# A change to a kernel

A Trainium2 kernel in raw Bass. Each change is traced through the code before it is run; then its result is given, and at the end why.

## The inputs

From the reference program:

~~~python
kernel_name = 'mk_dlrm_tower_d1_rec_r8_5e5980'
~~~

The reference program's inputs, by name, type and shape:

~~~text
r_dense_features: float32 [2048, 128]
ids: int32 [2048, 26]
tbl_0: float32 [1000, 128]
tbl_1: float32 [1250, 128]
tbl_2: float32 [12500, 128]
tbl_3: float32 [125000, 128]
tbl_4: float32 [1000, 128]
tbl_5: float32 [1000, 128]
tbl_6: float32 [12500, 128]
tbl_7: float32 [1250, 128]
tbl_8: float32 [1000, 128]
tbl_9: float32 [12500, 128]
tbl_10: float32 [12500, 128]
tbl_11: float32 [12500, 128]
tbl_12: float32 [1250, 128]
tbl_13: float32 [1000, 128]
tbl_14: float32 [12500, 128]
tbl_15: float32 [1250, 128]
tbl_16: float32 [12500, 128]
tbl_17: float32 [1000, 128]
tbl_18: float32 [12500, 128]
tbl_19: float32 [1250, 128]
tbl_20: float32 [1250, 128]
tbl_21: float32 [1250, 128]
tbl_22: float32 [1250, 128]
tbl_23: float32 [1000, 128]
tbl_24: float32 [1250, 128]
tbl_25: float32 [1000, 128]
W_top1: float32 [607, 512]
b_top1: float32 [512]
W_top2: float32 [512, 256]
b_top2: float32 [256]
W_top3: float32 [256, 1]
~~~

## The kernel

This version passes the check below.

~~~python
from contextlib import ExitStack
import concourse.bass as bass
from concourse import mybir
P = 128
ALU = mybir.AluOpType
ACT = mybir.ActivationFunctionType
F32 = mybir.dt.float32
I32 = mybir.dt.int32
U32 = mybir.dt.uint32
F32R = mybir.dt.float32r
VECTORS = 27
SPREAD = (1, 5, 6, 9, 14, 18, 24, 26, 2)
ORDER = [f for f in range(VECTORS) if f not in SPREAD] + list(SPREAD)
def dlrm_tower(nc, dense, ids, ids_by_item, tables, w1, w1_laid, b1, w2, b2, w3, out):
    B, D = dense.shape
    F = len(tables)
    N = F + 1
    H1, H2 = w1.shape[1], w2.shape[1]
    M1, M2 = H1 // P, H2 // P
    PAIRS = N * (N - 1) // 2
    R = 2 * P
    ROUNDS = B // R
    assert D == P and B % (2 * R) == 0 and w1.shape[0] == 2 * D + PAIRS and N == VECTORS
    PASSES = ROUNDS // 2
    Q = 4
    UNITS = 2
    QS = P // (UNITS * Q)
    COLS = 15
    JG = -(-COLS // Q)
    count = [min(JG, COLS - g * JG) for g in range(Q)]
    SECOND = 14
    merged = [(max(1, g * JG), min(12, g * JG + JG - 1) - max(1, g * JG) + 1) for g in range(Q)]
    PER_UNIT = Q * Q
    NA = ND = UNITS * PER_UNIT
    U = UNITS * 2
    NP = 32
    PAIR = 2 * N
    SLOT = 64
    assert QS * SLOT == 2 * 512 and PAIR <= SLOT
    NR = N - len(SPREAD)
    groups = [list(range(a, min(a + 4, NR))) for a in range(0, NR, 4)]
    NG = len(groups)
    X = len(SPREAD)
    V = tables[SPREAD[0] - 1].shape[0]
    KP = 125
    KH = 4
    KT = [tables[f - 1].shape[0] // KP for f in SPREAD]
    T0 = [sum(KT[:n]) for n in range(X + 1)]
    LONG, SHORT = max(KT), min(KT)
    assert all(tables[f - 1].shape[0] == KP * KT[n] for n, f in enumerate(SPREAD))
    PARTS = [{8: ((0, 4), (4, 4)), 10: ((0, 3), (3, 3), (6, 2), (8, 2))}[kt] for kt in KT]
    H0 = [sum(len(p) for p in PARTS[:n]) for n in range(X + 1)]
    H = H0[X]
    RING = 4
    NB = 3
    assert X == 9 and NG == 5 and H % RING == 0 and X % NB == 0
    with ExitStack() as ctx:
        def sb(name, shape, dt=F32):
            return ctx.enter_context(nc.sbuf_tensor(name, shape, dt))
        def ps(name, shape):
            return ctx.enter_context(nc.psum_tensor(name, shape, F32))
        def sem(name):
            return ctx.enter_context(nc.semaphore(name))
        ident = sb("ident", [P, P])
        idx_sb = sb("idx_sb", [P, 4, NR - 1], I32)
        idx = [idx_sb[:, v] for v in range(4)]
        rows = [sb(f"rows{u}", [P, NR, D]) for u in range(2)]
        vecs = [sb(f"vecs{s}", [P, 2, P, NP]) for s in range(2)]
        inter = sb("inter", [P, JG, P])
        x_hi = sb("x_hi", [P, JG + 1, R], F32R)
        x_lo = sb("x_lo", [P, JG + 1, R], F32R)
        w_hi = sb("w_hi", [P, JG + 1, H1], F32R)
        w_lo = sb("w_lo", [P, JG + 1, H1], F32R)
        w2_sb = sb("w2_sb", [P, M1, H2])
        small = sb("small", [P, M1 + 2 * M2])
        b1_sb, b2_sb, w3_sb = small[:, 0:M1], small[:, M1:M1 + M2], small[:, M1 + M2:]
        h1_sb = sb("h1_sb", [P, M1, R])
        h2_sb = h1_sb[:, 0:M2, :]
        w_dense1 = rows[1][:, NR - 8:NR - 4, :].rearrange("p s d -> p (s d)")
        w_dense2 = rows[1][:, NR - 4:NR, :].rearrange("p s d -> p (s d)")
        assert H1 == 4 * D
        ids_sb = sb("ids_sb", [P, NB, R], I32)
        y_wide = sb("y_wide", [P, 2 * R])
        y_sb = y_wide[0:1].rearrange("p (r n) -> p r n", r=2)
        unread = y_wide[64:P]
        row_of_i = [inter[:, n, 0:kt].bitcast(I32) for n, kt in enumerate((LONG, SHORT))]
        mask_i = inter[:, 2, 0:JG].bitcast(I32)
        mask_f = inter[:, 3, 0:JG]
        t_hi = sb("t_hi", [P, T0[X], D], F32R)
        t_lo = sb("t_lo", [P, T0[X], D], F32R)
        mask = sb("mask", [P, JG], I32)
        onehot = [sb(f"onehot{n}", [P, KH, R], F32R) for n in range(RING)]
        W_PIECES = ((0, 2), (4, 5), (2, 4))
        FIRST_W, DENSE_W, LAST_W = range(X, X + 3)
        PIECES = [0, 1, 2, 3, 4, 5, DENSE_W, *range(6, X), FIRST_W, LAST_W]
        N_PIECES = X + len(W_PIECES)
        SIZE = SHORT * D
        assert 8 * SIZE <= 2 * P * NP and SIZE == 2 * H1 == M1 * R and sorted(PIECES) == list(range(N_PIECES))
        def split_count(n):
            return PIECES.index(n) + 1
        def piece(n, hi):
            if n < X:
                return (t_hi if hi else t_lo)[0:KP, T0[n]:T0[n + 1]].rearrange("p t d -> p (t d)")
            a, b = W_PIECES[n - X]
            return (w_hi if hi else w_lo)[:, a:b, :].rearrange("p j n -> p (j n)")
        def staged_piece(n):
            if n < X:
                at = (n if n < 8 else (n - 8) * 2) * SIZE
                return vecs[1][:].rearrange("p t b n -> p (t b n)")[0:KP, at:at + KT[n] * D]
            if n == DENSE_W:
                return w_dense1
            return h1_sb[:].rearrange("p m r -> p (m r)")
        vec_ps = [ps(f"vec_ps{k}", [P, 512]) for k in range(2)]
        dots_ps = ps("dots_ps", [P, QS, SLOT])
        row_ps = ps("row_ps", [P, 512])
        row_of = {LONG: row_ps[:, 0:LONG], SHORT: row_ps[:, LONG:LONG + SHORT]}
        fetch_ps = ps("fetch_ps", [P, 512])[:, 0:R]
        mlp_ps = [ps(f"mlp_ps{m}", [P, 512])[:, 0:R] for m in range(2)]
        ident_set = sem("ident_set")
        ident_made = sem("ident_made")
        rows_counted = sem("rows_counted")
        rows_cast = sem("rows_cast")
        ids_in = [sem(f"ids_in{n}") for n in range(NB)]
        mask_begun = sem("mask_begun")
        mask_steps = sem("mask_steps")
        staged = [sem(f"staged{n}") for n in range(N_PIECES)]
        hi_made = sem("hi_made")
        lo_made = sem("lo_made")
        pads_zero = sem("pads_zero")
        dense_w_in = sem("dense_w_in")
        mlp_w_in = sem("mlp_w_in")
        dense_w_sum = sem("dense_w_sum")
        x_hi_made = sem("x_hi_made")
        x_lo_made = sem("x_lo_made")
        idx_in = [sem(f"idx_in{v}") for v in range(4)]
        dense_in = [sem(f"dense_in{u}") for u in range(2)]
        gathered = [[sem(f"gathered{u}_{k}") for k in range(NG)] for u in range(2)]
        tiles_begun = sem("tiles_begun")
        weights_left = sem("weights_left")
        pauses_begun = sem("pauses_begun")
        pauses_made = sem("pauses_made")
        transposed = sem("transposed")
        vecs_by_act = sem("vecs_by_act")
        vecs_by_dve = sem("vecs_by_dve")
        compared = sem("compared")
        onehot_used = sem("onehot_used")
        fetched = sem("fetched")
        dots_done = sem("dots_done")
        inter_by_act = sem("inter_by_act")
        inter_by_dve = sem("inter_by_dve")
        quadrants_begun = sem("quadrants_begun")
        h1_done = sem("h1_done")
        relu1_done = sem("relu1_done")
        h2_done = sem("h2_done")
        relu2_done = sem("relu2_done")
        y_done = sem("y_done")
        y_kept = sem("y_kept")
        y_free = sem("y_free")
        out_written = [sem(f"out_written{r}") for r in range(2)]
        def groups_of(tiles):
            return (tiles + 2) * NG
        def static(i):
            return isinstance(i, int)
        def items_made(i, r, k=0):
            return i * (2 * X) + (r + 1) * X + k
        def halves_made(i, r, k=0):
            return i * (2 * H) + (r + 1) * H + H0[k]
        def part_buffer(k, h):
            return onehot[(H0[k] + h) % RING]
        def ids_count(i, r, k):
            return i * (2 * (X // NB) * 16) + ((r + 1) * (X // NB) + k // NB + 1) * 16
        def passes(eng, step, last_step):
            step((0, 0), None)
            with eng.Fori(0, PASSES - 1) as i:
                step((i, 1), (i, 0))
                step((i + 1, 0), (i, 1))
            last_step(PASSES - 1)
        block = ctx.enter_context(nc.Block())
        @block.sync
        def _(sp):
            def load_idx(i, v):
                sp.dma_start(idx[v][:], ids[bass.ds(i * (4 * P) + v * P, P), :]).then_inc(idx_in[v], 16)
            def load_dense(i, v):
                u = v % 2
                sp.dma_start(rows[u][:, 0, :], dense[bass.ds(i * (4 * P) + v * P, P), :]).then_inc(dense_in[u], 16)
            def load_table(n):
                src = tables[SPREAD[n] - 1].rearrange("(p t) d -> p (t d)", t=KT[n])
                for a, b in ((0, 112), (112, KP)):
                    sp.dma_start(staged_piece(n)[a:b], src[a:b]).then_inc(staged[n], 16)
            def load_ids(i, r, k):
                r, k = r + k // X, k % X
                if not (static(i) and i == 0 and r == -1 and k < NB):
                    done = halves_made(i, r) + H0[k - NB + 1] if k >= NB else halves_made(i, r) - H + H0[X + k - NB + 1]
                    sp.wait_ge(compared, done)
                sp.dma_start(ids_sb[0:KP, k % NB, :],
                             ids_by_item[k:k + 1, bass.ds((i * 2 + r + 1) * R, R)].to_broadcast([KP, R])).then_inc(
                    ids_in[k % NB], 16)
            load_idx(0, 0)
            for k in range(NB):
                load_ids(0, -1, k)
            for n in range(8):
                load_table(n)
                if n < 2:
                    load_dense(0, n)
                    load_idx(0, n + 1)
            load_idx(0, 3)
            sp.dma_start(staged_piece(DENSE_W), w1_laid[:, 4 * H1:5 * H1]).then_inc(staged[DENSE_W], 16)
            sp.dma_start(w_dense2, w1[D + PAIRS:2 * D + PAIRS, :]).then_inc(dense_w_in, 16)
            sp.dma_start(staged_piece(FIRST_W), w1_laid[:, 0:2 * H1]).then_inc(staged[FIRST_W], 16)
            for k in range(NB, X + NB):
                load_ids(0, -1, k)
                for n in range(8, X):
                    if k == n - 3:
                        sp.wait_ge(lo_made, split_count((n - 8) * 2 + 1))
                        load_table(n)
            with nc.allow_non_contiguous_dma(reason="a few hundred numbers, once"):
                sp.dma_start(b1_sb, b1.rearrange("(m p) -> p m", p=P)).then_inc(mlp_w_in, 16)
                sp.dma_start(b2_sb, b2.rearrange("(m p) -> p m", p=P)).then_inc(mlp_w_in, 16)
                sp.dma_start(w3_sb, w3.rearrange("(m p) o -> p (m o)", p=P)).then_inc(mlp_w_in, 16)
            sp.dma_start(w2_sb[:], w2.rearrange("(m p) n -> p m n", p=P)).then_inc(mlp_w_in, 16)
            sp.wait_ge(lo_made, split_count(FIRST_W))
            sp.dma_start(staged_piece(LAST_W), w1_laid[:, 2 * H1:4 * H1]).then_inc(staged[LAST_W], 16)
            def refill(i, v):
                sp.wait_ge(transposed, i * (4 * NG) + groups_of(v + 1))
                load_dense(*((i, v + 2) if v < 2 else (i + 1, v - 2)))
                load_idx(i + 1, v)
            def write_y(i, r):
                sp.wait_ge(y_kept, i * 2 + r + 1)
                sp.dma_start(out[bass.ds((i * 2 + r) * R, R), :].rearrange("t o -> o t"), y_sb[:, r, :]).then_inc(
                    out_written[r], 16)
            def step(now, prev):
                i, r = now
                for k in range(NB, X + NB):
                    load_ids(i, r, k)
                    if k == 4:
                        refill(i, r * 2)
                    if k == 6:
                        refill(i, r * 2 + 1)
                if prev:
                    write_y(*prev)
            def last_step(i):
                write_y(i, 0)
                write_y(i, 1)
            for r in range(2):
                sp.sem_inc(out_written[r], 16)
            passes(sp, step, last_step)
            for r in range(2):
                sp.wait_ge(out_written[r], 16 + 16 * PASSES)
            for n in range(NB):
                sp.wait_ge(ids_in[n], 16 * (ROUNDS * (X // NB) + 1))
            for v in range(2):
                sp.wait_ge(idx_in[v], 16 * (PASSES + 1))
        @block.gpsimd
        def _(pool):
            PAUSES = NR - 1
            def pause(i, v, n):
                if static(i) and i == 0 and v == 0 and n == 0:
                    pool.wait_ge(ident_made, 1)
                else:
                    pool.wait_ge(pauses_made, i * (4 * PAUSES) + v * PAUSES + n)
                pool.sem_inc(pauses_begun, 1)
                pool.memset(unread, 0.0).then_inc(pauses_made, 1)
            def gather_tile(i, v, first):
                pool.wait_ge(idx_in[v], i * 16 + 16)
                pool.wait_ge(transposed, i * (4 * NG) + groups_of(v - 1))
                pool.sem_inc(tiles_begun, 1)
                for k, group in enumerate(groups):
                    for s in group:
                        if s == NR - 8 and first and v == 1:
                            pool.wait_ge(lo_made, split_count(DENSE_W))
                            pool.sem_inc(weights_left, 1)
                        if ORDER[s]:
                            f = ORDER[s]
                            nc.gpsimd.indirect_dma_start(
                                out=rows[v % 2][:, s, :], out_offset=None, in_=tables[f - 1][:, :],
                                in_offset=bass.IndirectOffsetOnAxis(ap=idx[v][:, s - 1:s].bitcast(U32), axis=0),
                            ).then_inc(gathered[v % 2][k], 16)
                            pause(i, v, s - 1)
            for n, kt in enumerate((LONG, SHORT)):
                pool.iota(row_of_i[n], pattern=[[1, kt]], base=0, channel_multiplier=kt).then_inc(rows_counted, 1)
            pool.iota(mask_i, pattern=[[-1, JG]], base=0, channel_multiplier=1).then_inc(mask_begun, 1)
            pool.memset(ident[:], 1.0).then_inc(ident_set, 1)
            pool.wait_ge(ident_set, 1)
            pool.affine_select(out=ident[:], in_=ident[:], compare_op=ALU.is_equal, fill=0.0, base=0,
                               pattern=[[-1, P]], channel_multiplier=1).then_inc(ident_made, 1)
            for v in range(4):
                gather_tile(0, v, True)
            with pool.Fori(0, PASSES - 1) as i:
                for v in range(4):
                    gather_tile(i + 1, v, False)
        @block.tensor
        def _(pe):
            def transpose_rows(i, v, ks):
                u = v % 2
                for k in ks:
                    group = groups[k]
                    kk = v * NG + k
                    n_gathers = len([s for s in group if ORDER[s]])
                    pe.wait_ge(gathered[u][k], i * (32 * n_gathers) + (v // 2 + 1) * 16 * n_gathers)
                    if k == 0:
                        pe.wait_ge(dense_in[u], i * 32 + (v // 2 + 1) * 16)
                    freed = vecs_by_dve if kk % 2 else vecs_by_act
                    pe.wait_ge(freed, i * (2 * NG) + kk // 2 + 1)
                    for n, s in enumerate(group):
                        last = pe.transpose(vec_ps[kk % 2][:, n * P:(n + 1) * P], rows[u][:, s, :], ident[:])
                    last.then_inc(transposed, 1)
            def dots(i, v, u):
                vs = vecs[v // 2][:, v % 2]
                first = static(i) and i == 0 and v == 0
                if u == 0:
                    end = (v + 1) * NG
                    pe.wait_ge(vecs_by_act, i * (2 * NG) + (end + 1) // 2 + 1)
                    pe.wait_ge(vecs_by_dve, i * (2 * NG) + end // 2 + 1)
                    if v % 2 == 0:
                        pe.wait_ge(fetched, items_made(i, v // 2))
                    if first:
                        pe.wait_ge(pads_zero, 2)
                if not (first and u == 0):
                    pe.wait_ge(inter_by_act, i * (4 * NA) + v * NA + u * PER_UNIT)
                    pe.wait_ge(inter_by_dve, i * (4 * ND) + v * ND + u * PER_UNIT)
                for h in range(2):
                    for n in range(QS):
                        b = u * UNITS * 2 * QS + h * 2 * QS + n * 2
                        last = pe.matmul(dots_ps[h * 64:h * 64 + 64, n, 0:PAIR],
                                         vs[:, b:b + 2, :].rearrange("p b f -> p (b f)"), vs[:, b:b + 2, 0:N],
                                         start=True, stop=True)
                    last.then_inc(dots_done, 1)
            def fetch(i, r, k):
                items, before = items_made(i, r, k), halves_made(i, r, k)
                for h, (a, n) in enumerate(PARTS[k]):
                    pe.wait_ge(compared, before + h + 1)
                    if h == 0 and not (static(items) and items == 0):
                        pe.wait_ge(fetched, items)
                    for t in range(a, a + n):
                        for part in (t_hi, t_lo):
                            last = pe.matmul(fetch_ps, part[0:KP, T0[k] + t, :], part_buffer(k, h)[0:KP, t - a, :],
                                             start=(t == 0 and part is t_hi),
                                             stop=(t == KT[k] - 1 and part is t_lo))
                    last.then_inc(onehot_used, 1)
            def layer1(i, r, *ms):
                parts = i * 8 + (r + 1) * 4
                for m in ms:
                    if m == 0:
                        pe.wait_ge(lo_made, N_PIECES)
                        pe.wait_ge(x_hi_made, parts)
                        if not (static(i) and i == 0 and r == 0):
                            pe.wait_ge(y_kept, i * 2 + r)
                    elif m >= 2:
                        pe.wait_ge(relu1_done, i * (2 * M1) + r * M1 + m - 1)
                    for at in range(3 * (JG + 1)):
                        if at < 2 * (JG + 1):
                            jj, w, x = at // 2, (w_hi, w_lo)[at % 2], x_hi
                        else:
                            jj, w, x = at - 2 * (JG + 1), w_hi, x_lo
                            if m == 0 and jj == 0:
                                pe.wait_ge(x_lo_made, parts)
                        last = pe.matmul(mlp_ps[m % 2], w[:, jj, m * P:(m + 1) * P], x[:, jj, :],
                                         start=(at == 0), stop=(at == 3 * (JG + 1) - 1))
                    last.then_inc(h1_done, 1)
            def layer2(i, r, m):
                if m == 0:
                    pe.wait_ge(mlp_w_in, 64)
                    pe.wait_ge(relu1_done, i * (2 * M1) + (r + 1) * M1)
                for k in range(M1):
                    last = pe.matmul(mlp_ps[m], w2_sb[:, k, m * P:(m + 1) * P], h1_sb[:, k, :],
                                     start=(k == 0), stop=(k == M1 - 1))
                last.then_inc(h2_done, 1)
            def layer3(i, r):
                pe.wait_ge(relu2_done, i * (2 * M2) + (r + 1) * M2)
                for k in range(M2):
                    last = pe.matmul(mlp_ps[0][0:1], w3_sb[:, k:k + 1], h2_sb[:, k, :],
                                     start=(k == 0), stop=(k == M2 - 1))
                last.then_inc(y_done, 1)
            pe.sem_inc(transposed, groups_of(0))
            def step(now, prev):
                i, r = now
                v = r * 2
                if prev:
                    transpose_rows(i, v, (0, 1))
                    fetch(i, r, 0)
                    transpose_rows(i, v, (2, 3, 4))
                    layer1(*prev, 0)
                else:
                    for k in range(X):
                        pe.wait_ge(lo_made, split_count(k))
                        fetch(0, -1, k)
                        if k == 4:
                            pe.wait_ge(ident_made, 1)
                        if 4 <= k < 9:
                            transpose_rows(i, v, (k - 4,))
                    fetch(i, r, 0)
                dots(i, v, 0)
                fetch(i, r, 1)
                if prev:
                    layer1(*prev, 1)
                    layer1(*prev, 2)
                else:
                    transpose_rows(i, v + 1, (0, 1))
                fetch(i, r, 2)
                dots(i, v, 1)
                if prev:
                    transpose_rows(i, v + 1, (0, 1))
                if prev:
                    layer1(*prev, 3)
                transpose_rows(i, v + 1, (2, 3, 4))
                fetch(i, r, 3)
                dots(i, v + 1, 0)
                fetch(i, r, 4)
                if prev:
                    layer2(*prev, 0)
                fetch(i, r, 5)
                dots(i, v + 1, 1)
                fetch(i, r, 6)
                if prev:
                    layer2(*prev, 1)
                fetch(i, r, 7)
                fetch(i, r, 8)
                if prev:
                    layer3(*prev)
            def last_step(i):
                transpose_rows(i, 2, range(NG))
                layer1(i, 0, 0)
                dots(i, 2, 0)
                layer1(i, 0, 1, 2)
                dots(i, 2, 1)
                transpose_rows(i, 3, (0, 1))
                layer1(i, 0, 3)
                transpose_rows(i, 3, (2,))
                layer2(i, 0, 0)
                layer2(i, 0, 1)
                transpose_rows(i, 3, (3, 4))
                dots(i, 3, 0)
                layer3(i, 0)
                dots(i, 3, 1)
                layer1(i, 1, *range(M1))
                layer2(i, 1, 0)
                layer2(i, 1, 1)
                layer3(i, 1)
            passes(pe, step, last_step)
        def copy_vecs(eng, copy, i, v, k, done):
            kk = v * NG + k
            a, n = groups[k][0], len(groups[k])
            eng.wait_ge(transposed, i * (4 * NG) + groups_of(0) + kk + 1)
            copy(vecs[v // 2][:, v % 2, :, a:a + n],
                 vec_ps[kk % 2][:, 0:n * P].rearrange("p (f b) -> p b f", f=n)).then_inc(done, 1)
        def products_of(q, a, n):
            o = q % 2 * N
            return dots_ps[q * 32:q * 32 + N, :, o + a:o + a + n].rearrange("p s j -> p j s")
        def inter_of(u, q, g, a, n):
            return inter[g * 32:g * 32 + N, a:a + n, u * (Q * QS) + q * QS:u * (Q * QS) + (q + 1) * QS]
        def in_turn(x):
            return x.rearrange("p (h s two) -> p h two s", two=2, s=QS)
        @block.scalar
        def _(act):
            def copy_fetched(i, r, *ks):
                for k in ks:
                    act.wait_ge(onehot_used, halves_made(i, r, k) + len(PARTS[k]))
                    nc.scalar.copy(vecs[(r + 1) % 2][:, :, :, NR + k],
                                   fetch_ps.rearrange("p (t b) -> p t b", t=2)).then_inc(fetched, 1)
            act.sem_inc(vecs_by_act, 1)
            def split(n):
                act.wait_ge(staged[n], 32 if n < X else 16)
                if n == DENSE_W:
                    act.wait_ge(dense_w_sum, 1)
                nc.scalar.copy(piece(n, True), staged_piece(n)).then_inc(hi_made, 1)
            def take_vectors(i, v, *ks):
                for k in ks:
                    assert (v * NG + k) % 2 == 0
                    copy_vecs(act, nc.scalar.copy, i, v, k, vecs_by_act)
            def take_products(i, v, u):
                if u == 0 and not (static(i) and i == 0 and v == 0):
                    act.wait_ge(x_lo_made, i * 8 + v * 2)
                for q in range(Q):
                    act.wait_ge(dots_done, i * (8 * UNITS) + v * 2 * UNITS + u * 2 + q // 2 + 1)
                    for g in range(Q):
                        nc.scalar.copy(inter_of(u, q, g, 0, count[g]),
                                       products_of(q, g * JG, count[g])).then_inc(inter_by_act, 1)
            def split_input(i, v):
                mine = slice((v % 2) * P, (v % 2 + 1) * P)
                nc.scalar.copy(x_hi[:, JG, mine].rearrange("p (h two s) -> p h two s", two=2, s=QS),
                               in_turn(vecs[v // 2][:, v % 2, :, 0])).then_inc(x_hi_made, 1)
                act.wait_ge(inter_by_act, i * (4 * NA) + (v + 1) * NA)
                act.wait_ge(inter_by_dve, i * (4 * ND) + (v + 1) * ND)
                nc.scalar.copy(x_hi[:, 0:JG, mine], inter[:]).then_inc(x_hi_made, 1)
            def rectify1(i, r, *ms):
                for m in ms:
                    if m == 0:
                        act.wait_ge(mlp_w_in, 64)
                    act.wait_ge(h1_done, i * (2 * M1) + r * M1 + m + 1)
                    nc.scalar.activation(h1_sb[:, m, :], mlp_ps[m % 2], ACT.Relu,
                                         bias=b1_sb[:, m:m + 1]).then_inc(relu1_done, 1)
            def rectify2(i, r, *ms):
                for m in ms:
                    act.wait_ge(h2_done, i * (2 * M2) + r * M2 + M2)
                    nc.scalar.activation(h2_sb[:, m, :], mlp_ps[m], ACT.Relu,
                                         bias=b2_sb[:, m:m + 1]).then_inc(relu2_done, 1)
            def step(now, prev):
                i, r = now
                v = r * 2
                if prev:
                    take_vectors(i, v, 0)
                    copy_fetched(i, r, 0)
                    take_vectors(i, v, 2, 4)
                    rectify1(*prev, 0)
                else:
                    for n in range(2):
                        split(n)
                    for n in range(X):
                        copy_fetched(0, -1, n)
                        if n + 2 < X:
                            if n + 2 == 6:
                                split(DENSE_W)
                            split(n + 2)
                        if n in (4, 6, 8):
                            take_vectors(i, v, n - 4)
                    split(FIRST_W)
                    copy_fetched(i, r, 0)
                    act.wait_ge(pads_zero, 1)
                take_products(i, v, 0)
                copy_fetched(i, r, 1)
                if prev:
                    rectify1(*prev, 1, 2)
                else:
                    take_vectors(i, v + 1, 1)
                copy_fetched(i, r, 2)
                take_products(i, v, 1)
                if prev:
                    take_vectors(i, v + 1, 1)
                else:
                    split(LAST_W)
                if prev:
                    rectify1(*prev, 3)
                split_input(i, v)
                take_vectors(i, v + 1, 3)
                copy_fetched(i, r, 3)
                take_products(i, v + 1, 0)
                copy_fetched(i, r, 4, 5)
                take_products(i, v + 1, 1)
                copy_fetched(i, r, 6)
                if prev:
                    rectify2(*prev, 0, 1)
                split_input(i, v + 1)
                copy_fetched(i, r, 7, 8)
            def last_step(i):
                take_vectors(i, 2, 0, 2, 4)
                rectify1(i, 0, 0)
                take_products(i, 2, 0)
                rectify1(i, 0, 1, 2)
                take_products(i, 2, 1)
                take_vectors(i, 3, 1)
                rectify1(i, 0, 3)
                split_input(i, 2)
                rectify2(i, 0, 0, 1)
                take_vectors(i, 3, 3)
                take_products(i, 3, 0)
                take_products(i, 3, 1)
                split_input(i, 3)
                rectify1(i, 1, *range(M1))
                rectify2(i, 1, 0, 1)
            passes(act, step, last_step)
        @block.vector
        def _(dve):
            def compare(i, r, k, first=0, last=None):
                r, k = r + k // X, k % X
                before = halves_made(i, r, k)
                for h, (a, n) in list(enumerate(PARTS[k]))[first:last]:
                    if h == 0:
                        dve.wait_ge(ids_in[k % NB], ids_count(i, r, k))
                    if not (static(before) and before + h < RING):
                        dve.wait_ge(onehot_used, before + h - RING + 1)
                    dve.tensor_tensor(
                        part_buffer(k, h)[0:KP, 0:n],
                        ids_sb[0:KP, k % NB, :].rearrange("p (o r) -> p o r", o=1).to_broadcast([KP, n, R]),
                        row_of[KT[k]][0:KP, a:a + n].rearrange("p (t o) -> p t o", o=1).to_broadcast([KP, n, R]),
                        ALU.is_equal).then_inc(compared, 1)
            dve.sem_inc(vecs_by_dve, 1)
            dve.wait_ge(rows_counted, 2)
            for n, kt in enumerate((LONG, SHORT)):
                dve.tensor_copy(row_of[kt], row_of_i[n]).then_inc(rows_cast, 1)
            dve.wait_ge(rows_cast, 2)
            def split(n):
                dve.wait_ge(hi_made, split_count(n))
                dve.tensor_tensor(piece(n, False), staged_piece(n), piece(n, True).bitcast(F32),
                                  ALU.subtract).then_inc(lo_made, 1)
            def make_mask():
                dve.wait_ge(mask_begun, 1)
                dve.tensor_copy(mask_f, mask_i).then_inc(mask_steps, 1)
                dve.wait_ge(mask_steps, 1)
                for g in range(Q):
                    mine = slice(g * 32, (g + 1) * 32)
                    dve.tensor_scalar(mask_f[mine], mask_f[mine], -float(g * (32 + JG) + SECOND // 2), None,
                                      ALU.add).then_inc(mask_steps, 1)
                dve.wait_ge(mask_steps, Q + 1)
                dve.tensor_tensor(mask_f, mask_f, mask_f, ALU.mult).then_inc(mask_steps, 1)
                dve.wait_ge(mask_steps, Q + 2)
                dve.tensor_scalar(mask[:], mask_f, 40.0, None, ALU.is_gt).then_inc(mask_steps, 1)
                dve.wait_ge(mask_steps, Q + 3)
                dve.memset(inter[:], 0.0).then_inc(pads_zero, 1)
                dve.memset(vecs[0][:, :, :, N:], 0.0).then_inc(pads_zero, 1)
            def sum_dense_weights():
                dve.wait_ge(dense_w_in, 16)
                dve.wait_ge(staged[DENSE_W], 16)
                dense_part = staged_piece(DENSE_W)
                dve.tensor_tensor(dense_part, dense_part, w_dense2, ALU.add).then_inc(dense_w_sum, 1)
            def take_vectors(i, v, *ks):
                for k in ks:
                    assert (v * NG + k) % 2 == 1
                    copy_vecs(dve, dve.tensor_copy, i, v, k, vecs_by_dve)
            def merge_products(i, v, u):
                for q in range(Q):
                    dve.wait_ge(inter_by_act, i * (4 * NA) + v * NA + u * PER_UNIT + (q + 1) * Q)
                    dve.sem_inc(quadrants_begun, 1)
                    for g, (c, n) in enumerate(merged):
                        a = c - g * JG
                        dve.copy_predicated(
                            inter_of(u, q, g, a, n),
                            mask[g * 32:g * 32 + N, a:a + n].rearrange("p (j s) -> p j s", s=1).to_broadcast([N, n, QS]),
                            products_of(q, c + SECOND, n)).then_inc(inter_by_dve, 1)
            def split_input(i, v):
                mine = slice((v % 2) * P, (v % 2 + 1) * P)
                dve.wait_ge(x_hi_made, i * 8 + v * 2 + 1)
                turned = [x[:, JG, mine].rearrange("p (h two s) -> p h two s", two=2, s=QS) for x in (x_hi, x_lo)]
                dve.tensor_tensor(turned[1], in_turn(vecs[v // 2][:, v % 2, :, 0]), turned[0].bitcast(F32),
                                  ALU.subtract).then_inc(x_lo_made, 1)
                dve.wait_ge(x_hi_made, i * 8 + v * 2 + 2)
                dve.tensor_tensor(x_lo[:, 0:JG, mine], inter[:], x_hi[:, 0:JG, mine].bitcast(F32),
                                  ALU.subtract).then_inc(x_lo_made, 1)
            def keep_y(i, r):
                dve.wait_ge(y_done, i * 2 + r + 1)
                dve.wait_ge(out_written[r], i * 16 + 16)
                dve.sem_inc(y_free, 1)
                dve.tensor_copy(in_turn(y_sb[:, r, :]),
                                mlp_ps[0][0:1].rearrange("p (h two s) -> p h two s", two=2, s=QS)).then_inc(y_kept, 1)
            def step(now, prev):
                i, r = now
                v = r * 2
                if prev:
                    take_vectors(i, v, 1, 3)
                    compare(i, r, 1)
                    compare(i, r, 2)
                else:
                    compare(0, -1, 0)
                    make_mask()
                    for k in range(X):
                        if k == 5:
                            sum_dense_weights()
                        if k == 6:
                            split(DENSE_W)
                        split(k)
                        compare(0, -1, k, 2)
                        if k + 1 < X:
                            compare(0, -1, k + 1, 0, 2)
                        if k in (6, 8):
                            take_vectors(i, v, k - 5)
                    dve.wait_ge(lo_made, split_count(X - 1))
                    dve.memset(vecs[1][:, :, :, N:], 0.0)
                    compare(i, r, 0)
                    compare(i, r, 1)
                    split(FIRST_W)
                    compare(i, r, 2)
                merge_products(i, v, 0)
                if not prev:
                    take_vectors(i, v + 1, 0)
                compare(i, r, 3)
                merge_products(i, v, 1)
                if prev:
                    take_vectors(i, v + 1, 0)
                else:
                    split(LAST_W)
                take_vectors(i, v + 1, 2)
                split_input(i, v)
                take_vectors(i, v + 1, 4)
                compare(i, r, 4)
                compare(i, r, 5)
                merge_products(i, v + 1, 0)
                compare(i, r, 6)
                compare(i, r, 7)
                merge_products(i, v + 1, 1)
                compare(i, r, 8)
                split_input(i, v + 1)
                compare(i, r, 9)
                if prev:
                    keep_y(*prev)
            def last_step(i):
                take_vectors(i, 2, 1, 3)
                merge_products(i, 2, 0)
                merge_products(i, 2, 1)
                take_vectors(i, 3, 0, 2)
                split_input(i, 2)
                take_vectors(i, 3, 4)
                merge_products(i, 3, 0)
                keep_y(i, 0)
                merge_products(i, 3, 1)
                split_input(i, 3)
                keep_y(i, 1)
            passes(dve, step, last_step)
TABLES = [f"tbl_{f}" for f in range(26)]
INPUTS = ["r_dense_features", "ids", *TABLES, "W_top1", "b_top1", "W_top2", "b_top2", "W_top3"]
def columns_of_pairs():
    pairs = {}
    for c in range(15):
        for i in range(VECTORS):
            if 0 < (i - c) % VECTORS <= 13:
                pairs[i, c] = c
            elif 1 <= c <= 12 and i != c + 14:
                pairs[i, c] = c + 14
    assert len({frozenset(p) for p in ((i, j) for (i, _), j in pairs.items())}) == len(pairs) == 351
    return pairs
def lay_out_w1(w1):
    import numpy as np
    n, d = VECTORS, 128
    laid = np.zeros((128, 5, w1.shape[1]), w1.dtype)
    for (i, c), j in columns_of_pairs().items():
        g, jj = divmod(c, 4)
        a, b = sorted((ORDER[i], ORDER[j]))
        laid[32 * g + i, jj] = w1[d + a * n - a * (a + 1) // 2 + b - a - 1]
    laid[:, 4] = w1[:d]
    return laid.reshape(128, -1)
def kernel(**inputs):
    import numpy as np
    import concourse.bacc as bacc
    from concourse.bass_utils import run_bass_kernel_spmd
    nc = bacc.Bacc("TRN2", target_bir_lowering=False, num_devices=1, dynamic_dma_scratch_size=2048)
    given = {name: np.ascontiguousarray(inputs[name]) for name in INPUTS}
    given["W_top1_laid"] = lay_out_w1(given["W_top1"])
    ids = given["ids"]
    given["ids"] = np.concatenate([ids, ids[:256]])[:, [f - 1 for f in ORDER[1:VECTORS - len(SPREAD)]]]
    given["ids_by_item"] = np.concatenate([ids, ids[:256]])[:, [f - 1 for f in SPREAD]].T
    given = {name: np.ascontiguousarray(a) for name, a in given.items()}
    arrays, aps = {}, {}
    for name, a in given.items():
        arrays[f"in_{name}"] = a
        aps[name] = nc.dram_tensor(f"in_{name}", a.shape, mybir.dt.from_np(a.dtype), kind="ExternalInput").ap()
    batch = aps["r_dense_features"].shape[0]
    out = nc.dram_tensor("out", (batch, 1), F32, kind="ExternalOutput").ap()
    dlrm_tower(nc, aps["r_dense_features"], aps["ids"], aps["ids_by_item"], [aps[t] for t in TABLES], aps["W_top1"],
               aps["W_top1_laid"], aps["b_top1"], aps["W_top2"], aps["b_top2"], aps["W_top3"], out)
    r = run_bass_kernel_spmd(nc, [arrays], core_ids=[0])
    return r.results[0]["out"]
~~~

## The check

Each version is built for the chip and then run in the instruction-level simulator with its race detector on. The run must end, and the outputs must be finite and agree with the reference within bounds. A version can fail by a data race, a semaphore race, a deadlock, NaN or inf, wrong values, a read of memory that it has not written, or a refusal by the build. The simulator fills memory that was never written with NaN and refuses most reads of bytes that still belong to an earlier tile. The race detector takes semaphore waits and drains, with what follows from them, as order. Queue order serves between TensorE's matmuls and transposes, except in the row-tile case below; on another engine it does not order a compute instruction's write after an earlier compute instruction's read, whatever the distance. It also counts as data races, when nothing orders them, two engines on one PSUM bank and 32-partition quadrant, reads included; two matmuls from different row tiles of one tiling mode into one bank and quadrant; and two Pool instructions in which different Q7 cores both read or both write the same 16 partitions, the cores being counted from each operand's start partition. A wait on an engine's compute instruction covers its earlier compute instructions. Most reads of SBUF or PSUM bytes last written under another tensor's name are refused, padding included.

## Change 1, to the kernel above

~~~diff
--- before.py
+++ after.py
@@ -11,7 +11,7 @@
 VECTORS = 27
 SPREAD = (1, 5, 6, 9, 14, 18, 24, 26, 2)
 ORDER = [f for f in range(VECTORS) if f not in SPREAD] + list(SPREAD)
-def dlrm_tower(nc, dense, ids, ids_by_item, tables, w1, w1_laid, b1, w2, b2, w3, out):
+def dlrm_tower(nc, dense, ids, ids_by_item, tables, w1, w1_laid, w2, small_laid, out):
     B, D = dense.shape
     F = len(tables)
     N = F + 1
@@ -80,9 +80,11 @@
         w_dense2 = rows[1][:, NR - 4:NR, :].rearrange("p s d -> p (s d)")
         assert H1 == 4 * D
         ids_sb = sb("ids_sb", [P, NB, R], I32)
+        ids_first = w2_sb[:].bitcast(I32)
+        assert H2 == R
         y_wide = sb("y_wide", [P, 2 * R])
         y_sb = y_wide[0:1].rearrange("p (r n) -> p r n", r=2)
-        unread = y_wide[64:P]
+        unread = y_wide[64:P, 0:448]
         row_of_i = [inter[:, n, 0:kt].bitcast(I32) for n, kt in enumerate((LONG, SHORT))]
         mask_i = inter[:, 2, 0:JG].bitcast(I32)
         mask_f = inter[:, 3, 0:JG]
@@ -92,7 +94,7 @@
         onehot = [sb(f"onehot{n}", [P, KH, R], F32R) for n in range(RING)]
         W_PIECES = ((0, 2), (4, 5), (2, 4))
         FIRST_W, DENSE_W, LAST_W = range(X, X + 3)
-        PIECES = [0, 1, 2, 3, 4, 5, DENSE_W, *range(6, X), FIRST_W, LAST_W]
+        PIECES = [0, 1, 2, 3, DENSE_W, *range(4, X), FIRST_W, LAST_W]
         N_PIECES = X + len(W_PIECES)
         SIZE = SHORT * D
         assert 8 * SIZE <= 2 * P * NP and SIZE == 2 * H1 == M1 * R and sorted(PIECES) == list(range(N_PIECES))
@@ -121,6 +123,7 @@
         rows_counted = sem("rows_counted")
         rows_cast = sem("rows_cast")
         ids_in = [sem(f"ids_in{n}") for n in range(NB)]
+        ids_first_in = sem("ids_first_in")
         mask_begun = sem("mask_begun")
         mask_steps = sem("mask_steps")
         staged = [sem(f"staged{n}") for n in range(N_PIECES)]
@@ -157,6 +160,7 @@
         y_kept = sem("y_kept")
         y_free = sem("y_free")
         out_written = [sem(f"out_written{r}") for r in range(2)]
+        FIRST_TURNS = (1, 3, 4, 6, 7)
         def groups_of(tiles):
             return (tiles + 2) * NG
         def static(i):
@@ -167,8 +171,14 @@
             return i * (2 * H) + (r + 1) * H + H0[k]
         def part_buffer(k, h):
             return onehot[(H0[k] + h) % RING]
+        def in_ring(k):
+            return k < NB or k >= NB + M1
+        def first_loads(place, end=X):
+            return len([k for k in range(end) if in_ring(k) and k % NB == place])
         def ids_count(i, r, k):
-            return i * (2 * (X // NB) * 16) + ((r + 1) * (X // NB) + k // NB + 1) * 16
+            if r < 0:
+                return first_loads(k % NB, k + 1) * 16
+            return i * (2 * (X // NB) * 16) + (first_loads(k % NB) + r * (X // NB) + k // NB + 1) * 16
         def passes(eng, step, last_step):
             step((0, 0), None)
             with eng.Fori(0, PASSES - 1) as i:
@@ -189,7 +199,10 @@
                     sp.dma_start(staged_piece(n)[a:b], src[a:b]).then_inc(staged[n], 16)
             def load_ids(i, r, k):
                 r, k = r + k // X, k % X
-                if not (static(i) and i == 0 and r == -1 and k < NB):
+                if r < 0:
+                    if k >= NB:
+                        sp.wait_ge(compared, H0[max(j for j in range(k) if in_ring(j) and j % NB == k % NB) + 1])
+                else:
                     done = halves_made(i, r) + H0[k - NB + 1] if k >= NB else halves_made(i, r) - H + H0[X + k - NB + 1]
                     sp.wait_ge(compared, done)
                 sp.dma_start(ids_sb[0:KP, k % NB, :],
@@ -198,28 +211,34 @@
             load_idx(0, 0)
             for k in range(NB):
                 load_ids(0, -1, k)
-            for n in range(8):
-                load_table(n)
-                if n < 2:
-                    load_dense(0, n)
-                    load_idx(0, n + 1)
-            load_idx(0, 3)
+            load_table(0)
+            load_table(1)
+            src = ids_by_item[NB:NB + M1, 0:R].rearrange("(o k) n -> o k n", o=1)
+            sp.dma_start(ids_first[0:KP], src.to_broadcast([KP, M1, R])).then_inc(ids_first_in, 16)
+            load_table(2)
+            load_dense(0, 0)
+            load_idx(0, 1)
+            load_table(3)
+            load_table(4)
             sp.dma_start(staged_piece(DENSE_W), w1_laid[:, 4 * H1:5 * H1]).then_inc(staged[DENSE_W], 16)
             sp.dma_start(w_dense2, w1[D + PAIRS:2 * D + PAIRS, :]).then_inc(dense_w_in, 16)
+            for n in range(5, 8):
+                load_table(n)
+            load_dense(0, 1)
+            load_idx(0, 2)
+            load_idx(0, 3)
             sp.dma_start(staged_piece(FIRST_W), w1_laid[:, 0:2 * H1]).then_inc(staged[FIRST_W], 16)
-            for k in range(NB, X + NB):
+            sp.dma_start(small[:], small_laid[:, :]).then_inc(mlp_w_in, 16)
+            for n in range(8, X):
+                sp.wait_ge(lo_made, split_count((n - 8) * 2 + 1))
+                load_table(n)
+            for k in range(NB + M1, X + NB):
                 load_ids(0, -1, k)
-                for n in range(8, X):
-                    if k == n - 3:
-                        sp.wait_ge(lo_made, split_count((n - 8) * 2 + 1))
-                        load_table(n)
-            with nc.allow_non_contiguous_dma(reason="a few hundred numbers, once"):
-                sp.dma_start(b1_sb, b1.rearrange("(m p) -> p m", p=P)).then_inc(mlp_w_in, 16)
-                sp.dma_start(b2_sb, b2.rearrange("(m p) -> p m", p=P)).then_inc(mlp_w_in, 16)
-                sp.dma_start(w3_sb, w3.rearrange("(m p) o -> p (m o)", p=P)).then_inc(mlp_w_in, 16)
+            sp.wait_ge(compared, H0[NB + M1])
             sp.dma_start(w2_sb[:], w2.rearrange("(m p) n -> p m n", p=P)).then_inc(mlp_w_in, 16)
-            sp.wait_ge(lo_made, split_count(FIRST_W))
-            sp.dma_start(staged_piece(LAST_W), w1_laid[:, 2 * H1:4 * H1]).then_inc(staged[LAST_W], 16)
+            def load_last_weights():
+                sp.wait_ge(lo_made, split_count(FIRST_W))
+                sp.dma_start(staged_piece(LAST_W), w1_laid[:, 2 * H1:4 * H1]).then_inc(staged[LAST_W], 16)
             def refill(i, v):
                 sp.wait_ge(transposed, i * (4 * NG) + groups_of(v + 1))
                 load_dense(*((i, v + 2) if v < 2 else (i + 1, v - 2)))
@@ -232,6 +251,8 @@
                 i, r = now
                 for k in range(NB, X + NB):
                     load_ids(i, r, k)
+                    if k == 3 and not prev:
+                        load_last_weights()
                     if k == 4:
                         refill(i, r * 2)
                     if k == 6:
@@ -247,7 +268,7 @@
             for r in range(2):
                 sp.wait_ge(out_written[r], 16 + 16 * PASSES)
             for n in range(NB):
-                sp.wait_ge(ids_in[n], 16 * (ROUNDS * (X // NB) + 1))
+                sp.wait_ge(ids_in[n], 16 * (first_loads(n) + (ROUNDS - 1) * (X // NB) + 1))
             for v in range(2):
                 sp.wait_ge(idx_in[v], 16 * (PASSES + 1))
         @block.gpsimd
@@ -359,7 +380,7 @@
                     last.then_inc(h1_done, 1)
             def layer2(i, r, m):
                 if m == 0:
-                    pe.wait_ge(mlp_w_in, 64)
+                    pe.wait_ge(mlp_w_in, 32)
                     pe.wait_ge(relu1_done, i * (2 * M1) + (r + 1) * M1)
                 for k in range(M1):
                     last = pe.matmul(mlp_ps[m], w2_sb[:, k, m * P:(m + 1) * P], h1_sb[:, k, :],
@@ -384,10 +405,10 @@
                     for k in range(X):
                         pe.wait_ge(lo_made, split_count(k))
                         fetch(0, -1, k)
-                        if k == 4:
+                        if k == 1:
                             pe.wait_ge(ident_made, 1)
-                        if 4 <= k < 9:
-                            transpose_rows(i, v, (k - 4,))
+                        if k in FIRST_TURNS:
+                            transpose_rows(i, v, (FIRST_TURNS.index(k),))
                     fetch(i, r, 0)
                 dots(i, v, 0)
                 fetch(i, r, 1)
@@ -467,6 +488,9 @@
                 for k in ks:
                     assert (v * NG + k) % 2 == 0
                     copy_vecs(act, nc.scalar.copy, i, v, k, vecs_by_act)
+            def zero_pads(s):
+                nc.scalar.copy(vecs[s][:, :, :, N:], inter[:, 0:2, :].rearrange("p t (b o) -> p t b o", o=1).to_broadcast(
+                    [P, 2, P, NP - N])).then_inc(pads_zero, 1)
             def take_products(i, v, u):
                 if u == 0 and not (static(i) and i == 0 and v == 0):
                     act.wait_ge(x_lo_made, i * 8 + v * 2)
@@ -485,7 +509,7 @@
             def rectify1(i, r, *ms):
                 for m in ms:
                     if m == 0:
-                        act.wait_ge(mlp_w_in, 64)
+                        act.wait_ge(mlp_w_in, 32)
                     act.wait_ge(h1_done, i * (2 * M1) + r * M1 + m + 1)
                     nc.scalar.activation(h1_sb[:, m, :], mlp_ps[m % 2], ACT.Relu,
                                          bias=b1_sb[:, m:m + 1]).then_inc(relu1_done, 1)
@@ -503,24 +527,28 @@
                     take_vectors(i, v, 2, 4)
                     rectify1(*prev, 0)
                 else:
-                    for n in range(2):
+                    for n in range(3):
                         split(n)
+                    act.wait_ge(pads_zero, 1)
+                    zero_pads(0)
                     for n in range(X):
                         copy_fetched(0, -1, n)
-                        if n + 2 < X:
-                            if n + 2 == 6:
+                        if n + 3 < X:
+                            if n + 3 == 4:
                                 split(DENSE_W)
-                            split(n + 2)
-                        if n in (4, 6, 8):
-                            take_vectors(i, v, n - 4)
-                    split(FIRST_W)
+                            split(n + 3)
+                        if n in FIRST_TURNS[::2]:
+                            take_vectors(i, v, FIRST_TURNS.index(n))
+                    act.wait_ge(lo_made, split_count(X - 1))
+                    zero_pads(1)
                     copy_fetched(i, r, 0)
-                    act.wait_ge(pads_zero, 1)
+                    act.wait_ge(pads_zero, 3)
                 take_products(i, v, 0)
                 copy_fetched(i, r, 1)
                 if prev:
                     rectify1(*prev, 1, 2)
                 else:
+                    split(FIRST_W)
                     take_vectors(i, v + 1, 1)
                 copy_fetched(i, r, 2)
                 take_products(i, v, 1)
@@ -564,13 +592,18 @@
                 r, k = r + k // X, k % X
                 before = halves_made(i, r, k)
                 for h, (a, n) in list(enumerate(PARTS[k]))[first:last]:
-                    if h == 0:
+                    home = ids_sb[0:KP, k % NB, :]
+                    if r < 0 and not in_ring(k):
+                        home = ids_first[0:KP, k - NB, :]
+                        if h == 0:
+                            dve.wait_ge(ids_first_in, 16)
+                    elif h == 0:
                         dve.wait_ge(ids_in[k % NB], ids_count(i, r, k))
                     if not (static(before) and before + h < RING):
                         dve.wait_ge(onehot_used, before + h - RING + 1)
                     dve.tensor_tensor(
                         part_buffer(k, h)[0:KP, 0:n],
-                        ids_sb[0:KP, k % NB, :].rearrange("p (o r) -> p o r", o=1).to_broadcast([KP, n, R]),
+                        home.rearrange("p (o r) -> p o r", o=1).to_broadcast([KP, n, R]),
                         row_of[KT[k]][0:KP, a:a + n].rearrange("p (t o) -> p t o", o=1).to_broadcast([KP, n, R]),
                         ALU.is_equal).then_inc(compared, 1)
             dve.sem_inc(vecs_by_dve, 1)
@@ -596,7 +629,6 @@
                 dve.tensor_scalar(mask[:], mask_f, 40.0, None, ALU.is_gt).then_inc(mask_steps, 1)
                 dve.wait_ge(mask_steps, Q + 3)
                 dve.memset(inter[:], 0.0).then_inc(pads_zero, 1)
-                dve.memset(vecs[0][:, :, :, N:], 0.0).then_inc(pads_zero, 1)
             def sum_dense_weights():
                 dve.wait_ge(dense_w_in, 16)
                 dve.wait_ge(staged[DENSE_W], 16)
@@ -640,27 +672,27 @@
                     compare(i, r, 2)
                 else:
                     compare(0, -1, 0)
+                    compare(0, -1, 1)
                     make_mask()
-                    for k in range(X):
-                        if k == 5:
+                    split(0)
+                    for k in range(1, X):
+                        if k == 3:
                             sum_dense_weights()
-                        if k == 6:
+                        if k == 4:
                             split(DENSE_W)
                         split(k)
-                        compare(0, -1, k, 2)
                         if k + 1 < X:
-                            compare(0, -1, k + 1, 0, 2)
-                        if k in (6, 8):
-                            take_vectors(i, v, k - 5)
-                    dve.wait_ge(lo_made, split_count(X - 1))
-                    dve.memset(vecs[1][:, :, :, N:], 0.0)
+                            compare(0, -1, k + 1)
+                        if k == 5:
+                            take_vectors(i, v, 1)
+                    take_vectors(i, v, 3)
                     compare(i, r, 0)
                     compare(i, r, 1)
-                    split(FIRST_W)
-                    compare(i, r, 2)
                 merge_products(i, v, 0)
                 if not prev:
+                    compare(i, r, 2)
                     take_vectors(i, v + 1, 0)
+                    split(FIRST_W)
                 compare(i, r, 3)
                 merge_products(i, v, 1)
                 if prev:
@@ -723,6 +755,7 @@
     nc = bacc.Bacc("TRN2", target_bir_lowering=False, num_devices=1, dynamic_dma_scratch_size=2048)
     given = {name: np.ascontiguousarray(inputs[name]) for name in INPUTS}
     given["W_top1_laid"] = lay_out_w1(given["W_top1"])
+    given["small_laid"] = np.concatenate([given[name].reshape(-1, 128).T for name in ("b_top1", "b_top2", "W_top3")], axis=1)
     ids = given["ids"]
     given["ids"] = np.concatenate([ids, ids[:256]])[:, [f - 1 for f in ORDER[1:VECTORS - len(SPREAD)]]]
     given["ids_by_item"] = np.concatenate([ids, ids[:256]])[:, [f - 1 for f in SPREAD]].T
@@ -734,6 +767,6 @@
     batch = aps["r_dense_features"].shape[0]
     out = nc.dram_tensor("out", (batch, 1), F32, kind="ExternalOutput").ap()
     dlrm_tower(nc, aps["r_dense_features"], aps["ids"], aps["ids_by_item"], [aps[t] for t in TABLES], aps["W_top1"],
-               aps["W_top1_laid"], aps["b_top1"], aps["W_top2"], aps["b_top2"], aps["W_top3"], out)
+               aps["W_top1_laid"], aps["W_top2"], aps["small_laid"], out)
     r = run_bass_kernel_spmd(nc, [arrays], core_ids=[0])
     return r.results[0]["out"]
~~~

### Trace

1. The hunks, in order.
- Signature: `b1, b2, w3` go and `small_laid` arrives.
- `ids_first` is an I32 view of `w2_sb`; `unread` shrinks to 448 columns.
- `PIECES` moves DENSE_W to fifth.
- New semaphore `ids_first_in`; new tuple `FIRST_TURNS`; `in_ring`, `first_loads` and `ids_count` recount the loads of `ids_sb`.
- SP: new load order, new waits in `load_ids`, one DMA for `small`, w2 after a `compared` wait, LAST_W moved into step (0,0), new final `ids_in` counts.
- PE: `mlp_w_in` 32, and transposes after items 1, 3, 4, 6, 7.
- ACT: `zero_pads`, splits three ahead, FIRST_W later, `mlp_w_in` 32.
- DVE: `home` in `compare`, the two `vecs` pad memsets removed, first step reordered.
- Host: `small_laid` and the call.

2. Shapes. H1 = 512, H2 = R = 256, so M1 = 4, M2 = 2. `small_laid` is 4 + 2 + 2 = 8 columns on 128 rows, and `small` is `M1 + 2 * M2` = 8. `reshape(-1, 128).T` puts element m*128+p at (p, m), as the old `"(m p) -> p m"` did. The call passes `W_top2, small_laid, out` in the order of the signature. `w2_sb` is defined before `ids_first`, and [128, 4, 256] viewed as I32 keeps its shape. This closes.

3. Split order. PIECES is [0,1,2,3,10,4,5,6,7,8,9,11]. ACT runs 0, 1, 2, then after item 0 split 3, after item 1 DENSE and 4, then 5, 6, 7, 8, later FIRST_W and LAST_W. DVE runs 0, 1, 2, 3, DENSE, 4 to 8, FIRST_W, LAST_W. Both match, so every `split_count` names the intended piece: DENSE_W is 5, piece 8 is 10, FIRST_W is 11. The gather wait `split_count(DENSE_W)` for slot 10 of `rows[1]` therefore still covers both dense weight halves, since the sum precedes the hi copy and the hi copy precedes the lo subtraction.

4. Does `ids_sb` keep count? In-ring first items are 0, 1, 2, 7, 8: place 0 holds one, places 1 and 2 hold two each. `ids_count(0,-1,7)` is 32, after items 1 and 7. `(0,0,0)` is (1+0+0+1)*16 = 32, the second load of place 0; `(0,0,1)` is 48, the third of place 1. For r = 2 (reached as k = 9 from r = 1) the term is 2*3*16 = 96, equal to i+1 with r = 0. The loop's step adds nine items, three per place, so the middle trips hold. At the end place n has `first_loads(n)` + 1 from the next round's k = 0..2, plus 3 per step over ROUNDS-1 steps. That is the final wait.

5. Overwrites in `ids_sb`. Load 7 waits `compared` ≥ H0[2], load 8 waits H0[3]: items 1 and 2 are read. Loads 9, 10, 11 are r = 0, k = 0..2, and wait H0[7], H0[8], H0[9]. Their predecessors are items 0, 7, 8, all covered.

6. Who writes the bytes of `ids_first`? One DMA takes rows 3..6, columns 0:256, into [125, 4, 256] under the name `w2_sb`; `compare` reads `ids_first[0:KP, k - NB, :]` after `ids_first_in` 16. The row offset for r = -1 was 0, which matches. w2 is written after `compared` ≥ H0[7], which counts item 6 as compared, so neither the earlier DMA nor the DVE reads are open. PE and ACT wait for `mlp_w_in` 32, the full sum of both DMAs. No partial count can pass.

7. Can the new first step deadlock? With table lengths that fit the staging (1024 per item below 8, the long item last) H0 is 0, 2, .., 16, 20. DVE compares 0 and 1 (halves 0-3, no `onehot_used` wait), makes the mask, splits 0 and 1. Compare 2 needs `onehot_used` 2, from fetch 0, which needs `lo_made` 1. Compare 3 needs 4, from fetch 1, which needs `fetched` 1. ACT's route there is splits 0-2, `pads_zero` 1 (DVE sets it before split 0), `zero_pads(0)`, copy 0. Good.
ACT's DENSE split after copy 1 waits for `dense_w_sum`, which DVE gives after compare 3; that needs only copy 0. Good.

8. Transposes in that step. Group 0 follows fetch 1, and ACT takes it after copy 1; group 1 follows fetch 3, and DVE takes it after compare 6. Compare 6 needs `onehot_used` 10, fetch 4, and fetch 4 comes after group 1's transpose, whose bank is free by the seeded `vecs_by_dve` 1. Group 2 after fetch 4 needs `vecs_by_act` 2, given at n = 1. Group 3 after fetch 6 needs `vecs_by_dve` 2, given at DVE's k = 5. Group 4 after fetch 7 needs `vecs_by_act` 3, given at n = 4. Compare 8 needs up to `onehot_used` 16, fetch 7, whose `lo_made` 9 is split 7, done before. Split 8 follows and fetch 8 runs. No cycle.

9. Rest of step (0,0). `dots(0,0,0)` needs `vecs_by_act` 4 and `vecs_by_dve` 3: seed plus three and seed plus two. DVE does compares 0 and 1 of the new round, merges after ACT's copies, then compare 2 and group kk = 5. ACT splits FIRST_W after copy (0,0,1), which needs only compare 1. DVE's FIRST_W gives `lo_made` 11. SP, after load 3, waits exactly for 11 and loads LAST_W, then load 4. Does DVE need load 4 earlier? `compare(i, r, 4)` comes after split LAST_W, and load 3 precedes the SP wait. ACT's LAST_W waits only on that DMA. PE's kk = 9 needs `vecs_by_dve` 5, given by group kk = 7 after LAST_W. This terminates.

10. Staging. Table 8 starts at offset 0 and may reach table 1's area; SP waits `lo_made` 2 first. LAST_W reuses `h1_sb` after 11. FIRST_W is the first user there, so its early load meets nobody.

11. `zero_pads`. It is a ScalarE copy in SBUF, fp32, source [128,2,128,5] with a zero step, destination columns 27..31; the shapes agree. Source `inter[:, 0:2, :]` was zeroed by DVE, covered by `pads_zero` 1. Could a later write of `inter` race with the read? ACT is not ordered with itself by queue, but `act.wait_ge(pads_zero, 3)` precedes `take_products`, and DVE's merge waits for `inter_by_act`. `zero_pads(1)` covers staged tables of `vecs[1]`; `lo_made` 10 says every table was read by both engines. Copies into `vecs[1]` touch columns 18+k only.

12. Counts on `pads_zero`: DVE 1, then ACT 2 and 3, in chain, so each wait has one meaning. PE's wait for 2 means `vecs[0]` pads are written. `vecs[1]` pads are first read by PE in step (0,1), behind later `vecs_by_act` counts, which follow ACT's wait for 3. DVE's later writes into `vecs[1]` wait for `transposed`, and PE has by then waited for `lo_made` 10, so the removed DVE wait loses nothing.

13. `unread` is a smaller memset of bytes nobody reads. `FIRST_TURNS[::2]` is (1, 4, 7), giving groups 0, 2, 4, so the parity assertions hold.

14. Weighing. No fault was met. The riskiest new access is the w2 load over the ids held in the same buffer; `sp.wait_ge(compared, H0[NB + M1])` closes it. Second is the ACT read of `inter`, closed by the wait for 3. The forecast is a pass.

Verdict before the run: it passes the check (chance of passing: 88 in 100).

### Result

The version passed the check. It also gave the right result on a Trainium2 chip.

## Why change 1 passed

A near version failed with a data race:

~~~text
RaceCondition: Single-core race (core 0)
WRITE(inter) without proper synchronization with prior op READ(inter) which is Activation instruction #24, but this WRITE is only synchronized with Activation instructions through #23.
Prior Instruction I-3515 : ACT TensorCopy wait:S[lo_made]>=10 out=[dt.float32@vecs1_set+27:[[8192, 128], [32, 256], [1, 5]]] in=[dt.float32@inter_set:[[512, 128], [1, 256], [0, 5]]]  update:S[pads_zero]++1
Current Instruction I-3519 : ACT TensorCopy wait:S[dots_done]>=1 out=[dt.float32@inter_set:[[512, 27], [128, 4], [1, 16]]] in=[dt.float32@dots_ps_set:[[1024, 27], [1, 4], [64, 16]]]  update:S[inter_by_act]++1
~~~

From that version to this one:

~~~diff
--- before.py
+++ after.py
@@ -543,4 +543,5 @@
                     zero_pads(1)
                     copy_fetched(i, r, 0)
+                    act.wait_ge(pads_zero, 3)
                 take_products(i, v, 0)
                 copy_fetched(i, r, 1)
~~~

The most fragile place is the new `zero_pads(1)`. It reads `inter[:, 0:2, :]` on ScalarE, and soon afterwards `take_products(i, v, 0)` on the same engine writes `inter`. The check's statement decides the case: outside TensorE, queue order does not order a compute instruction's write after an earlier compute instruction's read.

The near version lacked only `act.wait_ge(pads_zero, 3)`. Its message names the pair: I-3515, the copy into `vecs1_set+27` that reads `inter_set`, is Activation instruction #24. I-3519 writes `inter_set` after waiting for `dots_done` 1, which covers Activation only through #23.

The code explains the gap. `dots(0, 0, 0)` waits for `pads_zero` 2, which `zero_pads(0)` supplies, and for `fetched` 9, whose last increment is the copy of item 8, issued just before `zero_pads(1)`. That this copy is #23 is likely; the message does not name it. Nothing on that path waits for the third increment.

In this version the DVE memset gives 1 and the two ACT copies give 2 and 3, so the wait for 3 means that the second read is complete. DVE's merges into `inter` follow through `inter_by_act`.

The reuse of `w2_sb` for first ids is held by `sp.wait_ge(compared, H0[NB + M1])`, a wait for 14 halves, before w2 is loaded.

The trace in hindsight. The forecast was right. Step 11 decided it: it asked whether a later write of `inter` could race with the read, and closed that with the wait for 3, the line whose absence the near version's message shows. Step 14 ranked the w2 load above it, yet named it second.

Step 9 is false in "which needs only compare 1": copy (0,0,1) waits for the fetch, which also waits for `fetched` 10 and stands behind `dots(0, 0, 0)` on PE. Those are met earlier, so its conclusion holds. Step 11's "touch columns 18+k only" holds for `copy_fetched`; from step (0,1) on, `take_vectors` also writes columns 0 to 17 of `vecs[1]`, which still leaves the pads alone.

The pass settles, for the check, the recounted `ids_in` values, the reordered splits and the moved LAST_W load. Step 7 took the table lengths from the staging layout rather than from printed shapes.

To carry over. When a pad fill moves to ScalarE and copies from a buffer that the same engine soon overwrites, find a completion wait that covers that very read (on it or on a later compute instruction of that engine), not only an earlier one, or an explicit drain, before the overwrite.
